# A change to a kernel

A Trainium2 kernel in raw Bass. Each change is traced through the code before it is run; then its result is given, and at the end why.

## The inputs

From the reference program:

~~~python
kernel_name = 'mk_adj_seq_d1_adj_128_027991'
_drawn_inputs = setup_inputs
def setup_inputs(seed: int = 0):
    np.random.seed(seed)
    _w = jnp.asarray
    def _rec_inputs():
        import jax
        import jax.numpy as jnp
        _gk = jax.random.key(seed)
        x = -0.003407 + 1.001 * jax.random.normal(jax.random.fold_in(_gk, 1), (3327, 128), jnp.float32)
        _a = jax.random.bernoulli(jax.random.fold_in(_gk, 2), 0.00120228, (3327, 3327))
        adj = _a.astype(jnp.int32)
        return x, adj
    x, adj = _rec_inputs()
    def _L0_gnn_setup():
        import jax, jax.numpy as jnp
        import numpy as np
        LAYER_IDX = 2
        T = 5
        K = 2
        EXP_DILATION = False
        QUANTILES = (0.25, 0.5, 0.75)
        SELF_RATIO = 0.5
        USE_SELF = True
        RESIDUAL = True
        key = jax.random.key(seed)
        kx, ka, kw = jax.random.split(key, 3)
        N, D = (1024, 128)
        x = jax.random.normal(kx, (N, D), dtype=jnp.float32)
        A = (jax.random.uniform(ka, (N, N)) < 0.05).astype(jnp.int32)
        W = jax.random.normal(kw, (D, D), dtype=jnp.float32) / np.sqrt(D).astype(np.float32)
        b = jnp.zeros((D,), dtype=jnp.float32)
        return {'x': x, 'A': A, 'W': W, 'b': b}
    _L0_gnn_all = _L0_gnn_setup()
    _L0_gnn_in = {k: v for k, v in _L0_gnn_all.items() if k in ('W', 'b', )}
    del _L0_gnn_all
    return {
        "x": x,
        "adj": adj,
        "L0_gnn_W": _L0_gnn_in["W"],
        "L0_gnn_b": _L0_gnn_in["b"],
    }
def setup_inputs(seed=0):
    import zlib
    import numpy as np
    out = dict(_drawn_inputs(seed))
    spreads = {'L0_gnn_b': (0.0, 0.1)}
    factors = {}
    for name, (base, spread) in spreads.items():
        noise = np.random.default_rng([zlib.crc32(name.encode()), seed]).standard_normal(out[name].shape)
        drawn = base * np.exp(spread * noise) if base else spread * noise
        out[name] = jnp.asarray(drawn.astype(out[name].dtype))
    for name, factor in factors.items():
        out[name] = (out[name] * factor).astype(out[name].dtype)
    return out
~~~

## The kernel

This version passes the check below. Parts that the changes do not touch are left out, as marked.

~~~python
from contextlib import ExitStack
import concourse.bass as bass
import numpy as np
from concourse import mybir
F32 = mybir.dt.float32
BF16 = mybir.dt.bfloat16
I32 = mybir.dt.int32
U32 = mybir.dt.uint32
ALU = mybir.AluOpType
ACT = mybir.ActivationFunctionType
AX = mybir.AxisListType
P = 128
D = 128
NT = 26
NP = NT * P
BLOCKS = ((0, 3), (3, 6), (6, 9), (9, 12), (12, 15), (15, 18), (18, 22), (22, 26))
NB = len(BLOCKS)
PAIRS = 3
ALONE = 2 * PAIRS
LAST = NB - 1
HALF = 64
OUT_OF_CLASS = 512
SPACE = 32
RING = 6
IN_FLIGHT = 3
STRIPS = 4
SW = NP // STRIPS
HW = SW // 2
QW = SW // 4
QSTEP = 256
ID_BITS = 10
KEYS = 8
MID = 16
LASTCODE = (1 << (ID_BITS + STRIPS - 1)) + (1 << ID_BITS) - 1
TABLE = LASTCODE + 1 - (1 << ID_BITS)
DUMMY = NP
NDUMMY = NB * P + MID
ROWS = DUMMY + NDUMMY
BIG = float(np.finfo(np.float32).max)
THIRD_HALF = float(np.float32(0.5) * np.float32(1.0 / 3.0))
UNIT = float(1 << ID_BITS)
WIDE = 4
LISTING = (6, 12, 18, 22, 24)
EARLY = BLOCKS[3][1]
def block_of(t):
    return next(b for b, (first, end) in enumerate(BLOCKS) if first <= t < end)
def last_tile(b):
    return BLOCKS[b][1] - 1
def rows_of(b):
    return (BLOCKS[b][1] - BLOCKS[b][0]) * P
def build(nc, N, x_table, xT_in, adj, wT_in, b, flag_rows, out):
    with ExitStack() as ctx:
        def sb(name, shape, dt):
            return ctx.enter_context(nc.sbuf_tensor(name, shape, dt))
        def psum(name, shape, dt=F32):
            return ctx.enter_context(nc.psum_tensor(name, shape, dt))
        def sem(name):
            return ctx.enter_context(nc.semaphore(name))
# ... lines 59 to 71 left out
        before = sb("before", [P, P], BF16)
# ... lines 73 to 101 left out
        removed = sb("removed", [P, 2, 8], F32)
        keys = sb("keys", [P, 2, 8], F32)
        found = sb("found", [P, 2, 8], F32)
        n_found = sb("n_found", [P, 2], F32)
        halves = sb("halves", [P, 2], F32)
        row_sum = sb("row_sum", [P, 2], F32)
# ... lines 108 to 111 left out
        valid = sb("valid", [P, NB], F32)
        idx_a = sb("idx_a", [P, 4], U32)
        idx_b = [sb(f"idx_b{i}", [P, KEYS], U32) for i in range(2)]
        idx_s = [sb(f"idx_s{i}", [P, KEYS], U32) for i in range(2)]
        is_mid = sb("is_mid", [P, NB], BF16)
        hot_mid = sb("hot_mid", [P, NB, MID], F32)
        gath_a = sb("gath_a", [P, 4, D], F32)
        gath_b = [sb(f"gath_b{i}", [P, KEYS, D], F32) for i in range(2)]
        gath_s = [sb(f"gath_s{i}", [P, KEYS, D], F32) for i in range(2)]
# ... lines 121 to 201 left out
        s_step = sem("vector_step")
# ... lines 203 to 216 left out
        s_mrec = sem("mid_rows_collected")
        s_idx_a = sem("indices_a_ready")
        s_idx_b = sem("indices_b_ready")
        s_idx_s = sem("indices_alone_ready")
        s_rows = sem("rows_of_slots_ready")
# ... lines 222 to 224 left out
        s_pads = sem("pads_written")
        s_gath_a = sem("rows_a_gathered")
        s_gath_b = [sem(f"rows_b_gathered{i}") for i in range(2)]
        s_gath_s = [sem(f"rows_alone_gathered{i}") for i in range(2)]
# ... lines 229 to 267 left out
            def load(t):
                if t >= RING:
                    sp.wait_ge(s_sq, t - RING + 1)
                if t >= IN_FLIGHT:
                    u = t - IN_FLIGHT
                    sp.wait_ge(s_adj[u % RING], 16 * (u // RING + 1))
                sp.dma_start(adj_ring[t % RING][:], adj[t * P:(t + 1) * P, :]).then_inc(s_adj[t % RING], 16)
            def write_out(u):
                first, end = BLOCKS[u]
                sp.wait_ge(s_res, u + 1)
                sp.dma_start(out[first * P:end * P, :].rearrange("(t p) d -> p t d", p=P),
                             res[u % 2][:, 0:end - first, :]).then_inc(s_out[u], 16)
# ... lines 280 to 312 left out
                    with sp.If(is_slow > 0):
                        sp.dma_start(a_row[:, 0:N], adj[bass.ds(r, 1), 0:N].broadcast_to([P, N])).then_inc(s_ra, 16)
                        sp.wait_ge(s_ro, 1)
                        sp.sem_clear(s_ro)
                        sp.dma_start(out[bass.ds(r, 1), :].rearrange("a d -> d a"), out_col[:],
                                     allow_slow_non_contiguous=True).then_inc(s_rw, 16)
                        sp.wait_ge(s_rw, 16)
                        sp.sem_clear(s_rw)
            for u in range(LAST):
                sp.wait_ge(s_out[u], 16)
            sp.wait_ge(s_out[LAST], 32)
            sp.wait_ge(s_scat, 16)
        @block.gpsimd
        def _(pool):
            steps = [0]
            def step(ins):
                steps[0] += 1
                ins.then_inc(s_pool_step, 1)
                pool.wait_ge(s_pool_step, steps[0])
            def numbers(ap, pattern, base, by_partition):
                return nc.gpsimd.iota(ap, pattern, base=base, channel_multiplier=by_partition,
                                      allow_small_or_imprecise_dtypes=True)
            step(nc.gpsimd.memset(ones_bf[:], 1.0))
            step(nc.gpsimd.affine_select(out=before[:], in_=ones_bf[:], compare_op=ALU.is_gt, fill=0.0, base=0,
                                         pattern=[[1, P]], channel_multiplier=-1))
            nc.gpsimd.affine_select(out=before[:], in_=before[:], compare_op=ALU.not_equal, fill=float(-OUT_OF_CLASS),
                                    base=0, pattern=[[1, P]], channel_multiplier=-1)
            numbers(slot_code[:], [[1, P]], -OUT_OF_CLASS, 0)
            nc.gpsimd.memset(classes[:, BLOCKS[ALONE][0]:NT, :], 0.0)
            nc.gpsimd.memset(unit_rows[:], 1.0 / UNIT)
            step(nc.gpsimd.memset(word_no[:], 0.0))
            numbers(word_no[0:1, :], [[QSTEP, 4], [0, QW]], 0, 0)
            step(numbers(word_no[SPACE:SPACE + 1, :], [[0, 4], [1, QW]], 0, 0))
            numbers(meta[:, :, 1], [[P, NT]], 0, 0)
            step(numbers(meta[:, :, 2], [[0, NT]], 0, 1))
            nc.gpsimd.sem_inc(s_const, 1)
            step(nc.gpsimd.memset(ident[:], 0.0))
            nc.gpsimd.affine_select(out=ident[:], in_=ident[:], compare_op=ALU.not_equal, fill=1.0, base=0,
                                    pattern=[[-1, P]], channel_multiplier=1)
            nc.gpsimd.memset(ones_f[:], 1.0)
            numbers(slot_no[:], [[1, MID]], 0, 0)
            for s in range(STRIPS):
                nc.gpsimd.memset(bit_mask[:, s:s + 1], (1 << (ID_BITS + s)) + (1 << ID_BITS) - 1)
            numbers(row_nos[:], [[1, WIDE * P]], 1, 0)
            numbers(row_base[:, 0:ALONE + 1], [[3 * P, ALONE + 1]], -1, 0)
            nc.gpsimd.memset(row_base[:, LAST:NB], float(BLOCKS[LAST][0] * P - 1))
            numbers(dummy_row[:], [[P, NB + 1]], DUMMY, 1)
            for s in range(2):
                nc.gpsimd.memset(pads[:, s, :], BIG if s % 2 else -BIG)
            nc.gpsimd.memset(gath_a[:], 0.0)
            for slots, filled in ((gath_b[0], 6), (gath_b[1], 6), (gath_s[0], 4), (gath_s[1], 4)):
                nc.gpsimd.memset(slots[:, 0:filled, :], 0.0)
                for s in range(filled, KEYS):
                    nc.gpsimd.memset(slots[:, s, :], BIG if s % 2 else -BIG)
            nc.gpsimd.memset(ones_i[:], 1)
            numbers(spread[:], [[1, 16], [0, 8]], 0, -1)
            step(numbers(part_i[:], [[0, 1]], 0, 1))
            nc.gpsimd.sem_inc(s_const, 1)
            def gather(slots, indices, k, landed):
                nc.gpsimd.indirect_dma_start(
                    slots[:, k, :], None, x_table, bass.IndirectOffsetOnAxis(ap=indices[:, k:k + 1], axis=0),
                    bounds_check=TABLE - 1, oob_is_err=False).then_inc(landed, 16)
            def gather_pair(j):
                pool.wait_ge(s_idx_a, j + 1)
                for k in range(4):
                    gather(gath_a, idx_a, k, s_gath_a)
                pool.wait_ge(s_idx_b, j + 1)
                if j >= 2:
                    pool.wait_ge(s_pads, j - 1)
                for k in range(KEYS):
                    gather(gath_b[j % 2], idx_b[j % 2], k, s_gath_b[j % 2])
            def gather_alone(i):
                pool.wait_ge(s_idx_s, i + 1)
                for k in range(KEYS):
                    gather(gath_s[i], idx_s[i], k, s_gath_s[i])
            for j in range(PAIRS):
                gather_pair(j)
            gather_alone(0)
            gather_alone(1)
            pool.wait_ge(s_midx, 1)
            pool.wait_ge(s_mpads, 1)
            for u in range(2):
                gather(mgath, midx, u, s_mgath)
            pool.wait_ge(s_sln, 1)
            n_slow = pool.value_load(slow_n[0:1, 0:1], min_val=0, max_val=N)
            pool.wait_ge(s_mrow, 1)
            pool.wait_ge(s_my, 1)
            for b in range(LAST):
                pool.wait_ge(s_out[b], 16)
            nc.gpsimd.indirect_dma_start(
                out, bass.IndirectOffsetOnAxis(ap=mrow[:], axis=0), my[:], None,
                bounds_check=ROWS - 1, oob_is_err=True, compute_op=ALU.add).then_inc(s_scat, 16)
            with pool.If(n_slow > 0):
                pool.wait_ge(s_slsc, 16)
                pool.wait_ge(s_slidx, 1)
                flags = flag_rows.rearrange("(r a) -> r a", a=1)
                for c in range(NB + 1):
                    n = P if c < NB else MID
                    nc.gpsimd.indirect_dma_start(
                        flags, bass.IndirectOffsetOnAxis(ap=flag_idx[0:n, c:c + 1], axis=0), ones_i[0:n, :], None,
                        bounds_check=ROWS - 1, oob_is_err=True).then_inc(s_slbad, 16)
                pool.wait_ge(s_slbad, 16 * (NB + 1))
        @block.scalar
        def _(act):
            def square(t):
                act.wait_ge(s_adj[t % RING], 16 * (t // RING + 1))
                if t >= RING:
                    act.wait_ge(s_w, t - RING + 1)
                with nc.allow_low_precision(reason="sums up to 256 are whole in bf16, larger ones stay large"):
                    nc.scalar.activation(sq_ring[t % RING][:], adj_ring[t % RING][:], ACT.Square,
                                         accum_out=meta[:, t, 0:1]).then_inc(s_sq, 1)
            def write_pads(j):
                act.wait_ge(s_first, j - 1)
                nc.scalar.activation(gath_b[j % 2][:, KEYS - 2:KEYS, :], pads[:], ACT.Copy).then_inc(s_pads, 1)
            def comb_copy(b):
                n = rows_of(b)
                act.wait_ge(s_combps, b + 1)
                if b >= 2:
                    act.wait_ge(s_outps, b - 1)
                nc.scalar.activation(comb[b % 2][:, 0:n], ps_comb[:, 0:n], ACT.Copy).then_inc(s_comb, 1)
            def out_copy(b):
                n = rows_of(b) // P
                act.wait_ge(s_outps, b + 1)
                if b >= 2:
                    act.wait_ge(s_out[b - 2], 16)
                nc.scalar.activation(res[b % 2][:, 0:n, :], ps_out[b % 2][:, 0:n * D].rearrange("p (t d) -> p t d", d=D),
                                     ACT.Copy).then_inc(s_res, 1)
            def find_spots(b):
                at = late_spots[:, b - 4, 0:rows_of(b)]
                act.wait_ge(s_rows, PAIRS if b < ALONE else b - PAIRS + 1)
                nc.scalar.activation(at, row_nos[:, 0:rows_of(b)], ACT.Square, bias=row_use[:, b:b + 1],
                                     scale=-1.0).then_inc(s_near, 1)
                act.wait_ge(s_near, b - 3)
                nc.scalar.activation(at, at, ACT.Relu, bias=ones_f[:, 0:1], scale=-1.0).then_inc(s_spots_late, 1)
            for u in range(2):
                act.wait_ge(s_vconst, 1)
                last = nc.scalar.activation(mgath[:, u, :], mid_pads[:], ACT.Copy)
            last.then_inc(s_mpads, 1)
            for t in range(NT):
                square(t)
                if t == 16:
                    write_pads(2)
                if t == 18:
                    comb_copy(0)
                if t == 21:
                    out_copy(0)
                    comb_copy(1)
            out_copy(1)
            comb_copy(2)
            find_spots(4)
            find_spots(5)
            out_copy(2)
            comb_copy(3)
            find_spots(6)
            out_copy(3)
            find_spots(7)
            comb_copy(4)
            comb_copy(5)
            out_copy(4)
            out_copy(5)
            comb_copy(6)
            out_copy(6)
            act.wait_ge(s_mT, 1)
            for sign in range(2):
                for u in range(2):
                    last = nc.scalar.activation(
                        mval[:, sign, :, u * 8:u * 8 + 8],
                        ps_mT[:, u * P:(u + 1) * P].rearrange("p (m s) -> p m s", s=8), ACT.Copy,
                        scale=-1.0 if sign else 1.0)
            last.then_inc(s_mval, 1)
            act.wait_ge(s_combps, NB)
            nc.scalar.activation(comb[LAST % 2][:, 0:P], ps_comb[:, 0:P], ACT.Copy).then_inc(s_comb, 1)
            act.wait_ge(s_yps, 1)
            nc.scalar.activation(y_sb[:], ps_y, ACT.Copy).then_inc(s_y, 1)
            act.wait_ge(s_myps, 1)
            nc.scalar.activation(my[:], ps_my, ACT.Copy).then_inc(s_my, 1)
            for h in range(2):
                act.wait_ge(s_outps, LAST + 1 + h)
                act.wait_ge(s_out[LAST - 2], 16)
                nc.scalar.activation(res[LAST % 2][:, 2 * h:2 * h + 2, :],
                                     ps_out[1 - h][:, 0:2 * D].rearrange("p (t d) -> p t d", d=D),
                                     ACT.Copy).then_inc(s_res, 1)
        @block.tensor
        def _(pe):
            def count_places(t):
                pe.wait_ge(s_class, t + 1)
                first, end = BLOCKS[block_of(t)]
                last = nc.tensor.matmul(ps_class[:, t, :], before[:], classes[:, t, :], start=(t == first),
                                        stop=True, skip_group_check=True)
                if t + 1 < end:
                    last = nc.tensor.matmul(ps_class[:, t + 1:end, :], ones_bf[:],
                                            classes[:, t:t + 1, :].broadcast_to([P, end - t - 1, 2]), start=False,
                                            stop=False, skip_group_check=True)
                last.then_inc(s_place, 1)
            def number_words(b):
                if b >= 2:
                    pe.wait_ge(s_wread, b - 1)
                for h in range(2):
                    part = slice(h * HW, (h + 1) * HW)
                    nc.tensor.matmul(ps_w[b % 2][h][:, 0:HW], unit_rows[:], word_no[:, part],
                                     start=True, stop=False, skip_group_check=True)
            def fill_words(t):
                b = block_of(t)
                end = t == last_tile(b)
# ... lines 517 to 527 left out
            def count_mid():
                pe.wait_ge(s_ismid, PAIRS + 2)
                for b in range(NB):
                    last = nc.tensor.matmul(ps_mid[:, b:b + 1], before[:], is_mid[:, b:b + 1], start=(b == 0),
                                            stop=True, skip_group_check=True)
                    if b < NB - 1:
                        last = nc.tensor.matmul(ps_mid[:, b + 1:NB], ones_bf[:],
                                                is_mid[:, b:b + 1].broadcast_to([P, NB - 1 - b]), start=False,
                                                stop=False, skip_group_check=True)
                last.then_inc(s_mplace, 1)
            def collect_mid():
                pe.wait_ge(s_mhot, 1)
                for b in range(NB):
                    last = nc.tensor.matmul(ps_mrec, hot_mid[:, b, :], rec[:, b, :], start=(b == 0), stop=(b == NB - 1))
                last.then_inc(s_mrec, 1)
# ... lines 543 to 575 left out
            def listed_part(b):
                first, end = BLOCKS[b]
                pe.wait_ge(s_comb, b + 1)
                for t in range(end - first):
                    last = nc.tensor.matmul(ps_out[b % 2][:, t * D:(t + 1) * D], comb[b % 2][:, t * P:(t + 1) * P],
                                            w_pool[:], start=False, stop=True, skip_group_check=True)
                last.then_inc(s_outps, 1)
            last_first, last_end = BLOCKS[LAST]
            def last_bank(t):
                return ps_out[1 - t // 2][:, t % 2 * D:t % 2 * D + D]
            def own_part_last():
                pe.wait_ge(s_res, LAST)
                for h in range(2):
                    nc.tensor.matmul(ps_out[1 - h][:, 0:2 * D], ones_bf[0:3 * SPACE, :],
                                     b_parts[:, 0:2, :].rearrange("p t d -> p (t d)"), start=True, stop=False,
                                     skip_group_check=True)
                for t in range(WIDE):
                    nc.tensor.matmul(last_bank(t), xT[:, (last_first + t) * P:(last_first + t + 1) * P], w_dense[:],
                                     start=False, stop=False, skip_group_check=True)
            def listed_part_last():
                pe.wait_ge(s_agg_s, 2)
                pe.wait_ge(s_comb, LAST)
                nc.tensor.transpose(ps_comb[:, 0:P], agg[:, LAST, :], ident[:]).then_inc(s_combps, 1)
                pe.wait_ge(s_comb, NB)
                nc.tensor.matmul(ps_y, comb[LAST % 2][:, 0:P], w_pool[:], start=True, stop=True).then_inc(s_yps, 1)
                pe.wait_ge(s_spots_late, 4)
                pe.wait_ge(s_y, 1)
                for t in range(WIDE):
                    nc.tensor.matmul(last_bank(t), late_spots[:, 3, t * P:(t + 1) * P], y_sb[:], start=False,
                                     stop=False, skip_group_check=True)
            def long_part():
                pe.wait_ge(s_mrow, 1)
                pe.wait_ge(s_my, 1)
                for t in range(WIDE):
                    last = nc.tensor.matmul(last_bank(t), mspots[:, t * P:(t + 1) * P], my[:], start=False, stop=True,
                                            skip_group_check=True)
                    if t % 2:
                        last.then_inc(s_outps, 1)
# ... lines 614 to 679 left out
        def _(dve):
            v = nc.vector
            steps = [0]
            def did(ins):
                steps[0] += 1
                ins.then_inc(s_step, 1)
                return steps[0]
            def need(n):
                dve.wait_ge(s_step, n)
            def step(ins):
                need(did(ins))
            def restart():
                dve.sem_clear(s_step)
                steps[0] = 0
# ... lines 694 to 714 left out
            step(v.tensor_scalar(mid_pads[:], pads[:, 1, :], sign_f[:, 0:1], None, ALU.mult))
            dve.sem_inc(s_vconst, 1)
            def class_rows(t):
                dve.wait_ge(s_sq, t + 1)
                b = block_of(t)
                n = meta[:, t, 0:1]
                if b < ALONE:
                    six = b % 2
                    did(v.tensor_scalar(classes[:, t, six:six + 1], n, 6.0, None, ALU.is_equal))
                    step(v.tensor_scalar(classes[:, t, 1 - six:2 - six], n, 7.0, None, ALU.is_ge))
                else:
                    step(v.tensor_scalar(classes[:, t, 0:1], n, 6.0, None, ALU.is_ge))
                dve.sem_inc(s_class, 1)
            def place_rows(t):
                dve.wait_ge(s_place, t + 1)
# ... lines 730 to 735 left out
                                         ps_class[:, t, :].unsqueeze(2).broadcast_to([P, 2, HALF]), ALU.is_equal))
                else:
                    step(v.tensor_tensor(one, slot_code[:], ps_class[:, t, 0:1].broadcast_to([P, P]), ALU.is_equal))
                for s in range(1, STRIPS):
                    last = v.tensor_scalar(hot[t % 3][:, s, :], one, float(1 << s), None, ALU.mult)
                last.then_inc(s_hot, 1)
            def list_words(b):
                dve.wait_ge(s_w, last_tile(b) + 1)
                bank = ps_w[b % 2]
                did(v.tensor_copy(rec[:, b, 0:3], bank[0][:, HW:HW + 3]))
                for q in range(4):
                    last = v.max(rec[:, b, 3 + 8 * q:11 + 8 * q], bank[q // 2][:, q % 2 * QW:q % 2 * QW + QW])
                step(last)
                dve.sem_inc(s_wread, 1)
            def find_keys(blocks):
                k, first = len(blocks), blocks[0]
                end = first + k
                n = rec[:, first:end, 0]
                whole = did(v.tensor_scalar(words_i[:, 0:k, :], rec[:, first:end, 3:35], UNIT, None, ALU.mult))
                g1 = did(v.tensor_scalar(gone[:, 0, 0:k], n, 8.0, 3.0, ALU.is_ge, ALU.add))
                v.tensor_scalar(is_mid[:, first:end], n, 11.0, None, ALU.is_ge).then_inc(s_ismid, 1)
                did(v.tensor_scalar(halves[:, 0:k], n, 8.5, -0.5, ALU.is_ge, ALU.add))
                need(whole)
                coded = did(v.tensor_tensor(
                    codes[:, 0:k, :, :].rearrange("p b w s -> p (b w) s"),
                    words_i[:, 0:k, :].rearrange("p b w -> p (b w)").unsqueeze(2).broadcast_to([P, 32 * k, STRIPS]),
                    bit_mask[:].unsqueeze(1).broadcast_to([P, 32 * k, STRIPS]), ALU.bitwise_and))
                need(g1)
                g2 = did(v.scalar_tensor_tensor(out=gone[:, 1, 0:k], in0=n, scalar=10.0, in1=gone[:, 0, 0:k],
                                                op0=ALU.is_ge, op1=ALU.add))
                rs = did(v.tensor_tensor(row_sum[:, 0:k], rec[:, first:end, 1], rec[:, first:end, 2], ALU.add))
                need(coded)
                for i in range(k):
                    listed = did(v.max(top8[:, i, :], codes[:, i, :, :].rearrange("p w s -> p (w s)")))
                need(g2)
                gn = gone[:, 1, 0:k]
                od = did(v.scalar_tensor_tensor(out=odd[:, 0:k], in0=gn, scalar=-2.0, in1=n, op0=ALU.mult, op1=ALU.add))
                eq = did(v.tensor_tensor(is_gone[:, 0:k, :], slot_no[:, 1:8].unsqueeze(1).broadcast_to([P, k, 7]),
                                         gn.unsqueeze(2).broadcast_to([P, k, 7]), ALU.is_equal))
                need(rs)
                did(v.tensor_tensor(row_off[:, first:end], row_sum[:, 0:k], row_base[:, first:end], ALU.subtract))
                need(max(listed, od))
                did(v.scalar_tensor_tensor(out=removed[:, 0:k, 0], in0=odd[:, 0:k], scalar=0.0, in1=top8[:, 0:k, 0],
                                           op0=ALU.is_equal, op1=ALU.mult))
                need(eq)
                rm = did(v.tensor_tensor(removed[:, 0:k, 1:8], is_gone[:, 0:k, :], top8[:, 0:k, 1:8], ALU.mult))
                did(v.scalar_tensor_tensor(out=target[:, 0:k], in0=n, scalar=-2.0, in1=odd[:, 0:k], op0=ALU.add,
                                           op1=ALU.add))
                need(rm)
                for i in range(k):
                    left = did(v.match_replace(rest[:, i, :], removed[:, i, :],
                                               codes[:, i, :, :].rearrange("p w s -> p (w s)"), 0.0))
                need(left)
                for i in range(k):
                    last = did(v.max(keys[:, i, :], rest[:, i, :]))
                need(last)
            def turned(out_, keys_):
                return v.tensor_scalar(out_, keys_, -1.0, float(LASTCODE), ALU.mult, ALU.add)
            lo, hi = slice(0, HALF), slice(HALF, P)
            def list_pair(j):
                b0, b1 = 2 * j, 2 * j + 1
                both = slice(b0, b1 + 1)
                find_keys((b0, b1))
                did(turned(idx_a[lo, :], keys[lo, 0, 0:4]))
                seen = did(v.tensor_scalar(found[:], keys[:], UNIT, None, ALU.is_ge))
                step(turned(idx_a[hi, :], keys[hi, 1, 0:4]))
                dve.sem_inc(s_idx_a, 1)
                did(turned(idx_b[j % 2][hi, :], keys[hi, 0, :]))
                need(seen)
                counted = did(v.tensor_reduce(n_found[:], found[:], AX.X, ALU.add))
                step(turned(idx_b[j % 2][lo, :], keys[lo, 1, :]))
                dve.sem_inc(s_idx_b, 1)
                did(v.tensor_scalar(bound_b[j % 2][hi, :], halves[hi, 0:1], -BIG, 2.0, ALU.mult, ALU.mult))
                need(counted)
                checked = did(v.tensor_tensor(valid[:, both], n_found[:], target[:], ALU.is_equal))
                did(v.tensor_scalar(bound_b[j % 2][lo, :], halves[lo, 1:2], -BIG, 2.0, ALU.mult, ALU.mult))
                need(checked)
                step(v.tensor_tensor(row_use[:, both], row_off[:, both], valid[:, both], ALU.mult))
                dve.sem_inc(s_rows, 1)
            def list_alone(i):
                b = ALONE + i
                find_keys((b,))
                step(turned(idx_s[i][:], keys[:, 0, :]))
                dve.sem_inc(s_idx_s, 1)
                seen = did(v.tensor_scalar(found[:, 0, :], keys[:, 0, :], UNIT, None, ALU.is_ge))
                h2 = did(v.tensor_scalar(halves[:, 1:2], rec[:, b, 0:1], 6.5, -0.5, ALU.is_le, ALU.add))
                need(seen)
                counted = did(v.tensor_reduce(n_found[:, 0:1], found[:, 0, :], AX.X, ALU.add))
                need(h2)
                did(v.tensor_scalar(bound_s[i][:], halves[:], -BIG, 2.0, ALU.mult, ALU.mult))
                need(counted)
                step(v.tensor_tensor(valid[:, b:b + 1], n_found[:, 0:1], target[:, 0:1], ALU.is_equal))
                step(v.tensor_tensor(row_use[:, b:b + 1], row_off[:, b:b + 1], valid[:, b:b + 1], ALU.mult))
                dve.sem_inc(s_rows, 1)
            def find_spots(b):
                if b >= 2:
                    dve.wait_ge(s_combps, b - 1)
                v.tensor_scalar(spots[b % 2][:, 0:rows_of(b)], row_nos[:, 0:rows_of(b)], row_use[:, b:b + 1], None,
                                ALU.is_equal).then_inc(s_spots, 1)
            def place_mid():
                dve.wait_ge(s_mplace, 1)
                v.tensor_tensor(hot_mid[:], slot_code[:, 0:MID].unsqueeze(1).broadcast_to([P, NB, MID]),
                                ps_mid.unsqueeze(2).broadcast_to([P, NB, MID]), ALU.is_equal).then_inc(s_mhot, 1)
            def low_high(dst_lo, dst_hi, a, c):
                if dst_lo is not None:
                    did(v.tensor_tensor(dst_lo, a, c, ALU.min))
                if dst_hi is not None:
                    did(v.tensor_tensor(dst_hi, a, c, ALU.max))
            def layer_done():
                need(steps[0])
            def pool_a(j):
                dve.wait_ge(s_gath_a, 4 * 16 * (j + 1))
                g = gath_a[:].rearrange("p (a c) d -> p a c d", c=2)
                low_high(a_low[:, 0:2, :], a_low[:, 2:4, :], g[:, :, 0, :], g[:, :, 1, :])
                layer_done()
                did(v.tensor_tensor(a_sum[:, 0, :], a_low[:, 2, :], a_low[:, 3, :], ALU.min))
                step(v.tensor_tensor(a_sum[:, 1, :], a_low[:, 0, :], a_low[:, 1, :], ALU.add))
                did(v.tensor_tensor(agg[lo, 2 * j, :], a_sum[lo, 0, :], a_sum[lo, 1, :], ALU.add))
                step(v.tensor_tensor(agg[hi, 2 * j + 1, :], a_sum[hi, 0, :], a_sum[hi, 1, :], ALU.add))
                dve.sem_inc(s_agg_a, 1)
            def sort_pairs(slots):
                pg = slots[:].rearrange("p (a c) d -> p a c d", c=2)
                pb = quads_b[:].rearrange("p q (h c) d -> p (q h) c d", c=2)
                low_high(pb[:, :, 0, :], pb[:, :, 1, :], pg[:, :, 0, :], pg[:, :, 1, :])
                layer_done()
                qa = quads_a[:].rearrange("p q (h c) d -> p q h (c d)", h=2)
                qb = quads_b[:].rearrange("p q (h c) d -> p q h (c d)", h=2)
                low_high(qa[:, :, 0, :], qa[:, :, 1, :], qb[:, :, 0, :], qb[:, :, 1, :])
            def merge():
                A, B, S = quads_a, quads_b, merged
                layer_done()
                low_high(B[:, :, 1, :], B[:, :, 2, :], A[:, :, 1, :], A[:, :, 2, :])
                layer_done()
                low_high(S[:, 3:11:7, :], S[:, 1:9:7, :], B[:, 0, 1:3, :], B[:, 1, 1:3, :])
                low_high(S[:, 11, :], None, A[:, 0, 3, :], A[:, 1, 3, :])
                low_high(None, S[:, 0, :], A[:, 0, 0, :], A[:, 1, 0, :])
                layer_done()
                low_high(S[:, 4:6, :], S[:, 6:8, :], S[:, 10:12, :], S[:, 0:2, :])
                layer_done()
            def pool_b(j):
                S, T = merged, order
                did(v.tensor_tensor(T[:, 3, :], S[:, 3, :], S[:, 4, :], ALU.max))
                step(v.tensor_tensor(T[:, 0:3, :], S[:, 3:8:2, :], S[:, 4:9:2, :], ALU.min))
                did(v.scalar_tensor_tensor(out=pick[:, 0, :], in0=T[:, 0, :], scalar=bound_b[j % 2][:, 0:1],
                                           in1=T[:, 3, :], op0=ALU.max, op1=ALU.min))
                step(v.tensor_tensor(pick[:, 1, :], T[:, 1, :], T[:, 2, :], ALU.add))
                did(v.tensor_tensor(agg[hi, 2 * j, :], pick[hi, 0, :], pick[hi, 1, :], ALU.add))
                step(v.tensor_tensor(agg[lo, 2 * j + 1, :], pick[lo, 0, :], pick[lo, 1, :], ALU.add))
                dve.sem_inc(s_agg_b, 1)
            def sort_b(j):
                dve.wait_ge(s_gath_b[j % 2], KEYS * 16 * (j // 2 + 1))
                sort_pairs(gath_b[j % 2])
                dve.sem_inc(s_first, 1)
            def pool_alone(i):
                dve.wait_ge(s_gath_s[i], KEYS * 16)
                sort_pairs(gath_s[i])
                merge()
                S, T = merged, order
                did(v.tensor_tensor(T[:, 3:5, :], S[:, 3:6:2, :], S[:, 4:7:2, :], ALU.max))
                step(v.tensor_tensor(T[:, 0:3, :], S[:, 3:8:2, :], S[:, 4:9:2, :], ALU.min))
                did(v.scalar_tensor_tensor(out=pick[:, 0, :], in0=T[:, 0, :], scalar=bound_s[i][:, 0:1],
                                           in1=T[:, 3, :], op0=ALU.max, op1=ALU.min))
                step(v.scalar_tensor_tensor(out=pick[:, 1, :], in0=T[:, 4, :], scalar=bound_s[i][:, 1:2],
                                            in1=T[:, 2, :], op0=ALU.max, op1=ALU.min))
                step(v.tensor_tensor(pick[:, 2, :], pick[:, 0, :], pick[:, 1, :], ALU.add))
                v.tensor_tensor(agg[:, ALONE + i, :], pick[:, 2, :], T[:, 1, :], ALU.add).then_inc(s_agg_s, 1)
            class_rows(0)
            for t in range(NT):
                place_rows(t)
                if t + 1 < NT and t not in LISTING:
                    class_rows(t + 1)
                if t in (3, 9, 15):
                    list_words((t - 3) // 3)
                if t in (6, 12, 18):
                    j = (t - 6) // 6
                    list_words(2 * j + 1)
                    list_pair(j)
                if t == 7:
                    find_spots(0)
                    find_spots(1)
                if t in (17, 21):
                    find_spots((t - 9) // 4)
                if t == 10:
                    pool_a(0)
                if t == 13:
                    sort_b(0)
                if t == 14:
                    merge()
                    pool_b(0)
                if t == 16:
                    pool_a(1)
                if t == 19:
                    sort_b(1)
                if t == 20:
                    merge()
                    pool_b(1)
                if t == 22:
                    list_words(6)
                    list_alone(0)
                if t == 21:
                    pool_a(2)
                if t == 23:
                    sort_b(2)
                if t == 24:
                    merge()
                if t == 25:
                    pool_b(2)
                if t in LISTING:
                    class_rows(t + 1)
            list_words(7)
            list_alone(1)
            place_mid()
            counts = rec[:, :, 0]
            first_alone = BLOCKS[ALONE][0]
            ps_pairs, ps_alone = ps_class[:, 0:first_alone, :], ps_class[:, first_alone:NT, :]
            bad_rows = bad[:, NB:].rearrange("p (t c) -> p t c", c=2)
            ng = did(v.tensor_scalar(negative[:], ps_place[:, 0:2 * NT], 0.0, None, ALU.is_lt))
            signs = negative[:].rearrange("p (t c) -> p t c", c=2)
            did(v.scalar_tensor_tensor(out=bad_t[:, 0, :], in0=counts, scalar=6.0, in1=valid[:], op0=ALU.is_ge,
                                       op1=ALU.subtract))
            did(v.tensor_scalar(bad_t[:, 1, :], ps_mid, float(MID - OUT_OF_CLASS), None, ALU.is_lt))
            need(ng)
            did(v.scalar_tensor_tensor(out=bad_rows[:, 0:first_alone, :], in0=ps_pairs,
                                       scalar=float(HALF - OUT_OF_CLASS), in1=signs[:, 0:first_alone, :],
                                       op0=ALU.is_ge, op1=ALU.mult))
            did(v.scalar_tensor_tensor(out=bad_rows[:, first_alone:NT, :], in0=ps_alone,
                                       scalar=float(P - OUT_OF_CLASS), in1=signs[:, first_alone:NT, :],
                                       op0=ALU.is_ge, op1=ALU.mult))
            layer_done()
            did(v.tensor_tensor(bad[:, 0:NB], bad_t[:, 0, :], bad_t[:, 1, :], ALU.subtract))
            did(v.tensor_tensor(over_i[:], bad_rows[:, :, 0], bad_rows[:, :, 1], ALU.add))
            layer_done()
            v.tensor_reduce(slow_sum[:], bad[:], AX.X, ALU.add).then_inc(s_slsum, 1)
            S, T = merged, order
            gath = gath_s[0]
            pg = gath[:].rearrange("p (a c) d -> p a c d", c=2)
            pb = quads_b[:].rearrange("p q (h c) d -> p (q h) c d", c=2)
            qa = quads_a[:].rearrange("p q (h c) d -> p q h (c d)", h=2)
            qb = quads_b[:].rearrange("p q (h c) d -> p q h (c d)", h=2)
            n = mrec[:, 0:1]
            flat = mcodes[:].rearrange("p w s -> p (w s)")
            dve.wait_ge(s_mrec, 1)
            copied = did(v.tensor_copy(mrec[:], ps_mrec))
            dve.wait_ge(s_gath_s[0], KEYS * 16)
            did(v.tensor_tensor(pb[:, :, 0, :], pg[:, :, 0, :], pg[:, :, 1, :], ALU.min))
            need(copied)
            whole = did(v.tensor_scalar(mwords[:], mrec[:, 3:35], UNIT, None, ALU.mult))
            g1 = did(v.tensor_scalar(mgone[:, 0:1], n, 12.0, 5.0, ALU.is_ge, ALU.add))
            did(v.tensor_scalar(mless2[:], n, -2.0, None, ALU.add))
            pairs = did(v.tensor_tensor(pb[:, :, 1, :], pg[:, :, 0, :], pg[:, :, 1, :], ALU.max))
            need(whole)
            coded = did(v.tensor_tensor(mcodes[:], mwords[:].unsqueeze(2).broadcast_to([MID, 32, STRIPS]),
                                        bit_mask[0:MID, :].unsqueeze(1).broadcast_to([MID, 32, STRIPS]),
                                        ALU.bitwise_and))
            need(g1)
            g2 = did(v.scalar_tensor_tensor(out=mgone[:, 1:2], in0=n, scalar=14.0, in1=mgone[:, 0:1], op0=ALU.is_ge,
                                            op1=ALU.add))
            need(pairs)
            did(v.tensor_tensor(qa[:, :, 0, :], qb[:, :, 0, :], qb[:, :, 1, :], ALU.min))
            need(coded)
            first8 = did(v.max(mlist[:, 0:8], flat))
            need(g2)
            did(v.scalar_tensor_tensor(out=mgone[:, 2:3], in0=mgone[:, 1:2], scalar=-2.0, in1=n, op0=ALU.mult,
                                       op1=ALU.add))
            quads = did(v.tensor_tensor(qa[:, :, 1, :], qb[:, :, 0, :], qb[:, :, 1, :], ALU.max))
            need(first8)
            left = did(v.match_replace(mrest[:], mlist[:, 0:8], flat, 0.0))
            need(quads)
            A, B = quads_a, quads_b
            did(v.tensor_tensor(B[:, :, 1, :], A[:, :, 1, :], A[:, :, 2, :], ALU.min))
            need(left)
# ... lines 1007 to 1027 left out
            cut = did(v.tensor_scalar(mkeys[:], mtop[:], 0.0, float(LASTCODE), ALU.max, ALU.min))
            did(v.tensor_scalar(mfound[:], mtop[:], UNIT, None, ALU.is_ge))
            both = did(v.tensor_tensor(S[:, 6:8, :], S[:, 10:12, :], S[:, 0:2, :], ALU.max))
            need(cut)
            step(v.tensor_scalar(mkeys[:], mkeys[:], -1.0, float(LASTCODE), ALU.mult, ALU.add))
            dve.sem_inc(s_mkeys, 1)
            counted = did(v.tensor_reduce(mcount[:], mfound[:], AX.X, ALU.add))
            need(both)
            did(v.tensor_tensor(T[:, 3:5, :], S[:, 3:6:2, :], S[:, 4:7:2, :], ALU.max))
            need(counted)
            checked = did(v.scalar_tensor_tensor(out=mvalid[:, 0:1], in0=mcount[:], scalar=mgone[:, 2:3],
                                                 in1=mless2[:], op0=ALU.subtract, op1=ALU.is_equal))
# ... lines 1040 to 1043 left out
            scaled = did(v.tensor_scalar(mvalid[:, 1:2], mvalid[:, 0:1], THIRD_HALF, None, ALU.mult))
            did(v.scalar_tensor_tensor(out=mbad[:], in0=n, scalar=11.0, in1=mvalid[:, 0:1], op0=ALU.is_ge,
                                       op1=ALU.subtract))
            need(row)
# ... lines 1048 to 1057 left out
            step(v.tensor_scalar(mdiag[:, 1, :], ident[0:MID, 0:MID], mvalid[:, 1:2], None, ALU.mult))
            dve.sem_inc(s_mdiag, 1)
            picked = did(v.scalar_tensor_tensor(out=pick[:, 1, :], in0=T[:, 4, :], scalar=bound_s[0][:, 1:2],
                                                in1=T[:, 2, :], op0=ALU.max, op1=ALU.min))
# ... lines 1062 to 1071 left out
            need(chosen)
            chosen = did(v.tensor_reduce(midx_f[:], msel[:], AX.X, ALU.add))
            need(chosen)
            v.tensor_copy(midx[:], midx_f[:]).then_inc(s_midx, 1)
            need(inside)
            step(v.tensor_scalar(mspots[:], row_nos[0:MID, :], mlast[:, 2:3], None, ALU.is_equal))
            dve.sem_inc(s_mrow, 1)
            dve.wait_ge(s_mwide, 1)
            v.tensor_copy(slow_n[:], ps_slow).then_inc(s_sln, 1)
            step(v.tensor_copy(mscale[:], ps_mn[:, MID:2 * MID]))
            for q, (edge, op) in enumerate(((13.0, ALU.is_ge), (13.0, ALU.is_lt), (15.0, ALU.is_lt), (15.0, ALU.is_ge))):
                did(v.scalar_tensor_tensor(out=mwt[:, q, :], in0=ps_mn[:, 0:MID], scalar=edge,
                                           in1=mscale[:], op0=op, op1=ALU.mult))
# ... lines 1085 to 1098 left out
            layer_done()
            v.tensor_reduce(maggT[:], mpart[:], AX.X, ALU.add).then_inc(s_magg, 1)
            dve.wait_ge(s_sln, 1)
            n_slow = dve.value_load(slow_n[0:1, 0:1], min_val=0, max_val=N)
            with dve.If(n_slow > 0):
# ... lines 1104 to 1114 left out
                with dve.Fori(0, N) as r:
                    is_slow = dve.value_load(slow_row[0:1, bass.ds(r, 1)], min_val=0, max_val=1)
                    with dve.If(is_slow > 0):
# ... lines 1118 to 1136 left out
                        step(v.tensor_scalar(nb, nb, sc[:, 3:4], None, ALU.mult))
                        step(v.tensor_reduce(sc[:, 4:5], nb, AX.X, ALU.add))
                        step(v.tensor_tensor(vals[:, 0:N], xt, nb, ALU.mult))
                        step(v.tensor_scalar(nb, nb, -1.0, BIG, ALU.add, ALU.mult))
# ... lines 1141 to 1152 left out
                        for q, (mul, add, shift) in enumerate(((1.0, 3.0, 2), (1.0, 1.0, 1), (3.0, 3.0, 2))):
# ... lines 1154 to 1158 left out
                            step(v.scalar_tensor_tensor(out=nbr, in0=rank, scalar=sc[:, 7:8], in1=ranked,
                                                        op0=ALU.is_equal, op1=ALU.mult))
                            step(v.tensor_reduce(sc[:, 8 + q:9 + q], nbr, AX.X, ALU.add))
                        step(v.tensor_scalar(sc[:, 12:13], sc[:, 8:9], THIRD_HALF, None, ALU.mult))
                        step(v.scalar_tensor_tensor(out=sc[:, 13:14], in0=sc[:, 9:10], scalar=THIRD_HALF,
# ... lines 1164 to 1172 left out
def lay_out(x, adj, W):
    N = x.shape[0]
# ... lines 1175 to 1187 left out
def kernel(**inputs):
# ... lines 1189 to 1192 left out
    N = x.shape[0]
# ... lines 1194 to 1196 left out
    args = [nc.dram_tensor(name, a.shape, mybir.dt.from_np(a.dtype), kind="ExternalInput").ap()
            for name, a in arrays.items()]
    args.append(nc.dram_tensor("flag_rows", (ROWS,), I32, kind="Internal").ap())
    args.append(nc.dram_tensor("out_0", (ROWS, D), F32, kind="ExternalOutput").ap())
# ... lines 1201 to 1204 left out
~~~

## The check

Each version is built for the chip and then run in the instruction-level simulator with its race detector on. The run must end, and the outputs must be finite and agree with the reference within bounds. A version can fail by a data race, a semaphore race, a deadlock, NaN or inf, wrong values, a read of memory that it has not written, or a refusal by the build. The simulator fills memory that was never written with NaN and refuses most reads of bytes that still belong to an earlier tile.

## Change 1, to the kernel above

~~~diff
--- before.py
+++ after.py
@@ -373,14 +373,14 @@
                     slots[:, k, :], None, x_table, bass.IndirectOffsetOnAxis(ap=indices[:, k:k + 1], axis=0),
                     bounds_check=TABLE - 1, oob_is_err=False).then_inc(landed, 16)
             def gather_pair(j):
-                pool.wait_ge(s_idx_a, j + 1)
-                for k in range(4):
-                    gather(gath_a, idx_a, k, s_gath_a)
                 pool.wait_ge(s_idx_b, j + 1)
                 if j >= 2:
                     pool.wait_ge(s_pads, j - 1)
                 for k in range(KEYS):
                     gather(gath_b[j % 2], idx_b[j % 2], k, s_gath_b[j % 2])
+                pool.wait_ge(s_idx_a, j + 1)
+                for k in range(4):
+                    gather(gath_a, idx_a, k, s_gath_a)
             def gather_alone(i):
                 pool.wait_ge(s_idx_s, i + 1)
                 for k in range(KEYS):
@@ -450,7 +450,7 @@
             last.then_inc(s_mpads, 1)
             for t in range(NT):
                 square(t)
-                if t == 16:
+                if t == 13:
                     write_pads(2)
                 if t == 18:
                     comb_copy(0)
@@ -796,15 +796,15 @@
                 b0, b1 = 2 * j, 2 * j + 1
                 both = slice(b0, b1 + 1)
                 find_keys((b0, b1))
+                did(turned(idx_b[j % 2][hi, :], keys[hi, 0, :]))
+                seen = did(v.tensor_scalar(found[:], keys[:], UNIT, None, ALU.is_ge))
+                step(turned(idx_b[j % 2][lo, :], keys[lo, 1, :]))
+                dve.sem_inc(s_idx_b, 1)
                 did(turned(idx_a[lo, :], keys[lo, 0, 0:4]))
-                seen = did(v.tensor_scalar(found[:], keys[:], UNIT, None, ALU.is_ge))
+                need(seen)
+                counted = did(v.tensor_reduce(n_found[:], found[:], AX.X, ALU.add))
                 step(turned(idx_a[hi, :], keys[hi, 1, 0:4]))
                 dve.sem_inc(s_idx_a, 1)
-                did(turned(idx_b[j % 2][hi, :], keys[hi, 0, :]))
-                need(seen)
-                counted = did(v.tensor_reduce(n_found[:], found[:], AX.X, ALU.add))
-                step(turned(idx_b[j % 2][lo, :], keys[lo, 1, :]))
-                dve.sem_inc(s_idx_b, 1)
                 did(v.tensor_scalar(bound_b[j % 2][hi, :], halves[hi, 0:1], -BIG, 2.0, ALU.mult, ALU.mult))
                 need(counted)
                 checked = did(v.tensor_tensor(valid[:, both], n_found[:], target[:], ALU.is_equal))
@@ -915,31 +915,23 @@
                     find_spots(1)
                 if t in (17, 21):
                     find_spots((t - 9) // 4)
-                if t == 10:
-                    pool_a(0)
-                if t == 13:
-                    sort_b(0)
-                if t == 14:
+                if t in (10, 16):
+                    sort_b((t - 10) // 6)
+                if t in (11, 17):
                     merge()
-                    pool_b(0)
-                if t == 16:
-                    pool_a(1)
-                if t == 19:
-                    sort_b(1)
-                if t == 20:
-                    merge()
-                    pool_b(1)
+                    pool_b((t - 11) // 6)
+                if t in (14, 20):
+                    pool_a((t - 14) // 6)
                 if t == 22:
                     list_words(6)
                     list_alone(0)
-                if t == 21:
-                    pool_a(2)
                 if t == 23:
                     sort_b(2)
                 if t == 24:
                     merge()
                 if t == 25:
                     pool_b(2)
+                    pool_a(2)
                 if t in LISTING:
                     class_rows(t + 1)
             list_words(7)
~~~

### Trace

1. The diff, hunk by hunk.
 - `gather_pair(j)`: the four gathers into `gath_a` (indices `idx_a`, semaphore `s_gath_a`) move behind the eight into `gath_b[j % 2]`, with their wait on `s_idx_a`.
 - Scalar loop: `write_pads(2)` moves from after `square(16)` to after `square(13)`. It touches `gath_b[0]` slots 6 and 7, `s_first` and `s_pads`.
 - `list_pair`: `idx_b` is written and signalled first, then `idx_a`. The `n_found` reduction now sits between the two `idx_a` writes.
 - Vector main loop: `sort_b(0)`, `sort_b(1)` at t = 10, 16 (were 13, 19). `merge` and `pool_b` at 11, 17 (were 14, 20). `pool_a(0)`, `pool_a(1)` at 14, 20 (were 10, 16). `pool_a(2)` at 25 (was 21), after `pool_b(2)`.

2. `list_pair` internals. `find_keys` ends with `need(last)`, so `keys` is complete. `seen` is written from `keys`; `need(seen)` precedes the reduction into `n_found`. `step(turned(idx_b[j % 2][lo, :], ...))` waits for the full vector step count, so the `hi` half has landed too when `s_idx_b` rises. The same holds for `idx_a`: its `lo` write was counted before the last `step`. `need(counted)` still precedes `checked`. The block is sound inside the vector engine.

3. `write_pads(2)` at t = 13. It runs `act.wait_ge(s_first, 1)`. `s_first` is raised by `sort_b(0)` at vector t = 10, which needs `place_rows(10)`, hence class 10 and square 10. Before `sort_b(0)` the vector engine also runs `class_rows(11)`, which needs `s_sq` 12. Scalar has issued squares 0 to 13 by then. The gathers for `sort_b(0)` depend only on `s_idx_b` 1, raised at t = 6. No cycle shows in the printed lines.

4. Do the pads overwrite slots still being read? `sort_pairs` reads `gath_b[0]` in its first `low_high`, then `layer_done()` waits for both results, and only later does `dve.sem_inc(s_first, 1)` run. `gather_pair(2)` waits for `s_pads` 1 before refilling `gath_b[0]`. The change leaves this chain intact.

5. Buffers of the b side. `idx_b[0]` is written at t = 6 and again at t = 18. Between them `sort_b(0)` at t = 10 waits for `KEYS * 16 * 1` = 128 on `s_gath_b[0]`, so all eight gathers have landed. `idx_b[1]` is written at t = 12 only. `bound_b[0]` is written at 6, read at 11, rewritten at 18. `quads_a`, filled at 10, is used by `merge` at 11 with `layer_done()` in front. At 16 and 17 the pattern repeats. Closed.

6. The a side has one `gath_a` and one `idx_a` for all pairs, so the order is worked out again. Old vector order: `list_pair(0)` at 6, `pool_a(0)` at 10, `list_pair(1)` at 12, `pool_a(1)` at 16, `list_pair(2)` at 18, `pool_a(2)` at 21. Each `pool_a(j)` held the wait `dve.wait_ge(s_gath_a, 4 * 16 * (j + 1))` ahead of the next listing. New order: 6, `list_pair(1)` at 12, `pool_a(0)` at 14, `list_pair(2)` at 18, `pool_a(1)` at 20, `pool_a(2)` at 25. The question is what now separates pair 0's use from pair 1's.

7. `idx_a` first. After t = 6, `s_idx_a` is 1 and the Pool queue issues eight b gathers and then four gathers reading `idx_a[:, k:k + 1]`. At t = 12 `list_pair(1)` runs `did(turned(idx_a[lo, :], keys[lo, 0, 0:4]))`. The vector engine's only gather wait before that is `sort_b(0)`, on `s_gath_b[0]` ≥ 128. Those increments belong to the b gathers, which are issued before the a gathers, so they say nothing about the later four. The Trainium skill, in its page on DMA bandwidth and descriptors, makes a DMA's own full completion count the author's ordering. Nothing waits on `s_gath_a` before the rewrite. Reads of `idx_a` by pair 0's gathers and the rewrite are unordered.

8. Could a hidden line order them? `place_rows` and `fill_words` are partly left out, but `pool_a(0)` itself runs at t = 14 on the vector engine. That settles the next buffer without any hidden line.

9. `gath_a`. At t = 12 `dve.sem_inc(s_idx_a, 1)` brings `s_idx_a` to 2. On the Pool queue `gather_pair(1)` waits for `s_idx_b` ≥ 2 (raised just before), skips the `s_pads` wait since j = 1, issues eight gathers into `gath_b[1]`, waits for `s_idx_a` ≥ 2, and issues four gathers that write `gath_a[:, 0:4, :]`. `pool_a(0)` at vector t = 14 reads `gath_a` through `g[:, :, 0, :]` and `g[:, :, 1, :]`. Its wait is `s_gath_a` ≥ 64. No wait on the Pool side ahead of pair 1's gathers names `s_agg_a`, `s_step` or any signal raised after that read. The writes of pair 1 and the read of pair 0 are unordered.

10. Does the distance t = 12 to t = 14 save it? The two iterations in between wait for `s_place` and `s_sq` only in the printed lines; they delay the vector engine, which makes an early overwrite more likely. The same skill page says two DMAs on one queue are not ordered in their writes, so pair 0's and pair 1's gathers into `gath_a` are also unordered with each other.

11. The semaphore of that wait. With pair 0 and pair 1 both possibly in flight, `s_gath_a` ≥ 64 can be met by a mixture from eight gathers. This is a semaphore hazard from the same cause. It is met at t = 14, after the `idx_a` rewrite at t = 12.

12. The later pairs repeat the fault: `list_pair(2)` at 18 releases gathers into `gath_a` while `pool_a(1)` reads at 20. After pair 2 no further a gather follows, so `pool_a(2)` at 25 loses nothing to a successor.

13. Tensor side. `turn` is partly left out; its waits on `s_agg_a` and `s_agg_b` are not visible. Both signals of each pair are raised by t = 14, 20 and 25, the same last iterations as before, so no printed line points to a hang.

14. Weighing. The b side and the pads close through `s_gath_b`, `s_first` and `s_pads`. The a side does not: `idx_a` is rewritten at t = 12 without waiting for its readers, and `gath_a` is refilled with no order against `pool_a(0)`. A race detector should meet the unordered memory accesses first; the ambiguous wait on `s_gath_a` comes later, and wrong values would be a consequence. The forecast is a data race.

Verdict before the run: it fails with a data race (chance of passing: 3 in 100).

### Result

The version failed with a data race.

~~~text
RaceCondition: Single-core race (core 0)
WRITE(idx_a) without proper synchronization with prior op READ(idx_a) that updates rows_a_gathered to 16, but this WRITE only waited on rows_a_gathered >= 0.
Prior Instruction I-309 :  PL DMACopy out=[dt.float32@gath_a_set:[[512, 128], [1, 128]]] in=[dt.float32@in_table_set:[[128, 8192], [1, 128]], dt.uint32@idx_a_set:[[4, 128], [1, 1]], R[Pool_val_8191_307]] queue=qPoolDynamic mode=Copy oob_is_err=False cce_op=AluOpType.bypass single_packet=False ant_dge_precooked=False  update:S[rows_a_gathered]+=16
Current Instruction I-1556 : DVE TensorScalarPtr out=[dt.uint32@idx_a_set:[[4, 64], [1, 4]]] in=[dt.float32@keys_set:[[16, 64], [1, 4]], -1, 9215] op0=AluOpType.mult reverse0=False op1=AluOpType.add reverse1=False apply_transpose=False is_tensor_scalar_addr=False is_scalar_tensor_tensor=False is_tensor_tensor_scan=False negate_second_output=False  update:S[vector_step]++1
~~~

## Trying a fix

Step 7 found this fault. WRITE(idx_a), I-1556, is the `lo` half (64 partitions) in `list_pair(1)`; READ(idx_a), I-309, is a pair 0 gather raising `rows_a_gathered` to 16, while the write had waited only for 0. The same patch covers `gath_a` (step 9) and pair 1 (step 12).

~~~diff
--- before.py
+++ after.py
@@ -921,6 +921,6 @@
                     merge()
                     pool_b((t - 11) // 6)
-                if t in (14, 20):
-                    pool_a((t - 14) // 6)
+                if t in (11, 17):
+                    pool_a((t - 11) // 6)
                 if t == 22:
                     list_words(6)
~~~

The waits for 64 and 128 on `s_gath_a` now precede the listings at 12 and 18, so index readers are done and `gath_a` is consumed before the next `s_idx_a` increment. Both gathers were released at 6 and 12, so no printed cycle forms. The b-first order and early pads stay. The risk is the partly hidden tensor schedule: against the original, `s_agg_a` rises later for all three pairs, at 11, 17 and 25. Chance of passing: 90 in 100.

The patched version passed the check.

The run confirms that `pool_a(0)` and `pool_a(1)` at 11 and 17 suffice, with the reordered b side and early pads; the patched version was not run on a chip. It cures the fault on `idx_a` and `gath_a`, and the partly hidden tensor schedule did not hang in this run. It gives up only the placement of two a reductions behind the next listing, at 14 and 20. No further printed place needs mending.

## Why change 1 failed

The rule comes from the message and the code: the rewrite of a buffer has to be ordered after its last reader has completed, which for `idx_a` the starting kernel does with a wait on the gathers' semaphore. The Trainium skill agrees that only a DMA's full increment shows completion. In the starting kernel `pool_a(0)` at t = 10 and `pool_a(1)` at t = 16 protected these lines, ahead of the listings at 12 and 18. A chip could be harmed too: the next pair's gathers may overwrite `gath_a` before `pool_a` reads it (not run).

The trace in hindsight. The forecast was right, and step 7 decided it. Step 10 is false in "The two iterations in between": only iteration 13 lies whole between 12 and 14, beside the rest of 12 and the head of 14. Step 13 is false in "`turn` is partly left out": no line of `turn` is printed at all. Step 8 sets hidden lines of `place_rows` aside without closing them; for `idx_a` the message settles this. The faults of steps 9 to 12, on `gath_a` and the shared count, follow from the code but were not reported; the patched version has none of them, because each of `pool_a(0)` and `pool_a(1)` ends before the next `s_idx_a` increment.

To carry over. When a consumer moves later past the refill of a single-buffered index or gather tile, check which wait still orders the old DMA's reads before the rewrite and the old data's use before the next DMA; a wait on the semaphore of a gather issued earlier does not.
